# A change to a kernel

A Trainium2 kernel in raw Bass. Each change is traced through the code before it is run; then its result is given, and at the end why.

## The inputs

From the reference program:

~~~python
kernel_name = 'mk_gnn_preln_d1_gnn_r8_6d8190'
_drawn_inputs = setup_inputs
def setup_inputs(seed: int=0):
    np.random.seed(seed)
    _w = jnp.asarray
    def _rec_inputs():
        import jax
        import jax.numpy as jnp
        _gk = jax.random.key(seed)
        x = -0.0006008 + 1.001 * jax.random.normal(jax.random.fold_in(_gk, 1), (6250, 256), jnp.float32)
        _s = jax.random.randint(jax.random.fold_in(_gk, 2), (50000,), 0, 6250, jnp.int32)
        _d = jax.random.randint(jax.random.fold_in(_gk, 3), (50000,), 0, 6250, jnp.int32)
        _loop = jnp.arange(6250, dtype=jnp.int32)
        src = jnp.concatenate([_s, _d, _loop])
        dst = jnp.concatenate([_d, _s, _loop])
        _o = jnp.argsort(dst, stable=True)
        src = src[_o]
        dst = dst[_o]
        edge_attr_256 = -0.000128692 + 0.999872 * jax.random.normal(jax.random.fold_in(_gk, 12), (106250, 256), jnp.float32)
        return (x, src, dst, edge_attr_256)
    x, src, dst, edge_attr_256 = _rec_inputs()
    def _L0_gnn_setup():
        import jax, jax.numpy as jnp
        import numpy as np
        N_NODES = 1250
        N_EDGES = 20000
        D_IN = 256
        D_EDGE = 256
        D_HID = 256
        D_OUT = 256
        key = jax.random.key(seed)
        ks = jax.random.split(key, 12)
        s = 1.0 / np.sqrt(D_IN)
        se = 1.0 / np.sqrt(D_EDGE)
        sh = 1.0 / np.sqrt(D_HID)
        return {'nfeat': jax.random.normal(ks[0], (N_NODES, D_IN), dtype=jnp.float32), 'efeat': jax.random.normal(ks[1], (N_EDGES, D_EDGE), dtype=jnp.float32), 'src': jax.random.randint(ks[2], (N_EDGES,), 0, N_NODES, dtype=jnp.int32), 'dst': jax.random.randint(ks[3], (N_EDGES,), 0, N_NODES, dtype=jnp.int32), 'Wq': jax.random.uniform(ks[4], (D_IN, D_HID), jnp.float32, -s, s), 'bq': jax.random.uniform(ks[5], (D_HID,), jnp.float32, -s, s), 'Wk': jax.random.uniform(ks[6], (D_IN, D_HID), jnp.float32, -s, s), 'bk': jax.random.uniform(ks[7], (D_HID,), jnp.float32, -s, s), 'We': jax.random.uniform(ks[8], (D_EDGE, D_HID), jnp.float32, -se, se), 'be': jax.random.uniform(ks[9], (D_HID,), jnp.float32, -se, se), 'Wr': jax.random.uniform(ks[10], (D_HID, D_OUT), jnp.float32, -sh, sh), 'br': jax.random.uniform(ks[11], (D_OUT,), jnp.float32, -sh, sh)}
    _L0_gnn_all = _L0_gnn_setup()
    _L0_gnn_in = {k: v for k, v in _L0_gnn_all.items() if k in ('Wq', 'bq', 'Wk', 'bk', 'We', 'be', 'Wr', 'br')}
    del _L0_gnn_all
    return {'x': x, 'src': src, 'dst': dst, 'edge_attr_256': edge_attr_256, 'L0_gnn_Wq': _L0_gnn_in['Wq'], 'L0_gnn_bq': _L0_gnn_in['bq'], 'L0_gnn_Wk': _L0_gnn_in['Wk'], 'L0_gnn_bk': _L0_gnn_in['bk'], 'L0_gnn_We': _L0_gnn_in['We'], 'L0_gnn_be': _L0_gnn_in['be'], 'L0_gnn_Wr': _L0_gnn_in['Wr'], 'L0_gnn_br': _L0_gnn_in['br']}
def setup_inputs(seed=0):
    import zlib
    import numpy as np
    out = dict(_drawn_inputs(seed))
    spreads = {}
    factors = {'L0_gnn_br': 6.673}
    for name, (base, spread) in spreads.items():
        noise = np.random.default_rng([zlib.crc32(name.encode()), seed]).standard_normal(out[name].shape)
        drawn = base * np.exp(spread * noise) if base else spread * noise
        out[name] = jnp.asarray(drawn.astype(out[name].dtype))
    for name, factor in factors.items():
        out[name] = (out[name] * factor).astype(out[name].dtype)
    return out
~~~

## The kernel

This version passes the check below. Parts that the changes do not touch are left out, as marked.

~~~python
import numpy as np
import concourse.bass as bass
from concourse import mybir
from contextlib import ExitStack
LANES = 128
NODES = 6250
EDGES = 106250
D = 256
HALVES = D // LANES
BLOCKS = 52
ROWS = BLOCKS * LANES
TILES = 4
GROUP = TILES * LANES
GROUPS = -(-EDGES // GROUP)
UNROLL = 4
BODIES = GROUPS // UNROLL
CHUNKS = 2
GPART = GROUPS // CHUNKS
WIN = 48
PASSES = -(-NODES // WIN)
NO_NODE = -1
EPS = 1e-5
NODE_BLOCKS = 50
NODE_PAIRS = NODE_BLOCKS // 2
FIRST_PAIRS = 2
PAIR_ORDER = tuple(range(FIRST_PAIRS, NODE_PAIRS)) + tuple(range(FIRST_PAIRS))
BLOCK_ORDER = tuple(2 * v + i for v in PAIR_ORDER for i in range(2))
EDGE_PAIRS = TILES // 2
ALL_PAIRS = NODE_PAIRS + EDGE_PAIRS
ALL_BLOCKS = 2 * ALL_PAIRS
NORM_PARTS = ((0, 4), (4, 8), (8, 16), (16, 28), (28, 40), (40, NODE_BLOCKS), (NODE_BLOCKS, ALL_BLOCKS))
# ... lines 32 to 36 left out
Q_SPAN = 2 * LANES - WIN
CLEAR_AHEAD = 2
CLEAR_BODIES = NODE_BLOCKS - CLEAR_AHEAD
BR_LO = 32
# ... lines 41 to 46 left out
LEAD = 2
WARM_TURNS = 40
WARM_BETWEEN = 8
# ... lines 50 to 57 stand in the diff
OUT_SPAN = (OUT_LAG - 2) * LANES
LAST_TILES = -(-EDGES // LANES) - (GROUPS - 1) * TILES
assert 0 < LAST_TILES < TILES and (PASSES - 1) * WIN >= (OUT_BODIES + 1) * LANES
assert Q_SPAN + WIN <= CLEAR_AHEAD * LANES and CLEAR_BODIES < STATIC_BODIES and PASSES * WIN <= NODE_BLOCKS * LANES
assert BODIES % 2 == 0 and Q_BODIES % 2 == 0 and BLOCKS == BODIES and (PASSES - 1) * WIN >= OUT_BODIES * LANES and len(TAIL) < NRING
assert NODE_BLOCKS * LANES >= PASSES * WIN and Q_BODIES + 2 < STATIC_BODIES
assert STATS_AHEAD + sum(STATS_OF_PAIR) == NODE_BLOCKS
assert EMPTY_BLOCK == NODE_BLOCKS - 1 and EMPTY_BLOCK % 2 == 1 and EMPTY_STEP < NODE_PAIRS - 1
assert GROUPS % UNROLL == 0 and GROUPS % CHUNKS == 0 and PASSES * WIN <= ROWS
def gnn_program(nc, x, dst_groups, dst_lanes, src_lanes, edges, Wq, bq, Wk, bk, We, be, Wr, br, out):
# ... lines 68 to 74 left out
    x_blocks = x.rearrange("(b p) d -> b p d", p=LANES)
# ... lines 76 to 79 left out
    with ctx:
# ... lines 81 to 87 left out
        window_cols = sb("window_cols", [LANES, PASSES * WIN], I16)
        lane_wrap = sb("lane_wrap", [2 * WIN, 1], F32)
        nought = sb("nought", [LANES, 1], F32)
        lane_node = sb("lane_node", [2 * WIN, PASSES], F32)
        lane_raw = lane_node
        lane_id = sb("lane_id", [2 * WIN, 1], F32)
        src_idx = sb("src_idx", [LANES, GROUPS, TILES], I32)
        dst_idx = sb("dst_idx", [LANES, GROUPS, TILES], I32)
        rel_idx = sb("rel_idx", [LANES, GROUPS, TILES], F32)
        rel_g = sb("rel_g", [GPART, CHUNKS, GROUP], I16)
        top_g = sb("top_g", [GPART, CHUNKS], F32)
        low_g = sb("low_g", [GPART, CHUNKS], F32)
        win_g = sb("win_g", [GPART, CHUNKS], F32)
# ... lines 101 to 104 left out
        before = sb("before", [LANES, 1], F32)
        table_of = sb("table_of", [LANES, 1], F32)
        in_order = sb("in_order", [LANES, 1], F32)
        narrow = sb("narrow", [LANES, 1], F32)
# ... lines 109 to 119 left out
        br_rows = sb("br_rows", [LANES, D], F32R)
        br_high = sb("br_high", [BR_LO + 1, D], F32R)
# ... lines 122 to 137 left out
        idx = sb("idx", [LANES, 4, TILES], I32)
        q_win = sb("q_win", [2 * WIN + 2, 4, D], F32R)
        rel_row = sb("rel_row", [2 * WIN, 4, GROUP], I16)
        pick = sb("pick", [2 * WIN + 2, 2, GROUP], F32R)
        send = sb("send", [LANES, 2, TILES, WIN], F32R)
        pre = sb("pre", [LANES, 2, TILES * D], F32)
        m_hi = sb("m_hi", [LANES, 2, TILES * D], F32R)
        m_lo = sb("m_lo", [LANES, 2, TILES * D], F32R)
        x_edge = edge[:, UNROLL - 1].rearrange("p h e -> p (h e)").rearrange("p (t d) -> p t d", d=D)
        x_all = ft[:].rearrange("p h r -> p (h r)").rearrange("p (b d) -> p b d", d=D)
        out_x = pre[:, 0].rearrange("p (s d) -> p s d", d=D)
        result = pre[:, 1].rearrange("p (s d) -> p s d", d=D)
        k_out = k_rows[:, 0:2].rearrange("p s t d -> p (s t d)").rearrange("p (v n) -> p v n", n=2 * D)
        q_parts = m_hi[:].rearrange("p s (b d) -> p b s d", d=D)
        dst_g = pre[0:GPART, 0, :].bitcast(I32).rearrange("p (c e) -> p c e", c=CHUNKS)
        w_raw = k_rows[:, 2].rearrange("p t d -> p (t d)").rearrange("p (h n) -> p h n", h=HALVES)
        we_raw = k_rows[:, 3, 0:HALVES]
# ... lines 155 to 161 stand in the diff
            own = own[:].rearrange("p (a b) d -> p a (b d)", a=2)
            more = more.rearrange("p (a n) -> p a n", a=2)
            return (own[:, 0], own[:, 1], more[:, 0], more[:, 1])
        pair_hi, pair_lo = pair_ring(hT_hi, m_lo[:, 0]), pair_ring(hT_lo, m_lo[:, 1])
        body_base, ahead = win_f, spans
        gap = rel_g[0:2 * WIN, 0, :]
# ... lines 168 to 179 left out
        s_brload = sem("output_bias_loaded")
# ... lines 181 to 183 left out
        s_rel = sem("rel_stored")
        s_prep = sem("prep_step")
# ... lines 186 to 194 left out
        s_blank = sem("bias_operands_blank")
# ... lines 196 to 198 left out
        s_bhi = sem("bias_hi_ready")
        s_blo = sem("bias_lo_ready")
# ... lines 201 to 213 left out
        s_hT = sem("h_transposed")
# ... lines 215 to 232 left out
        s_edge = [sem(f"edge_loaded_{u}") for u in range(UNROLL)]
        s_row = [sem(f"rel_row_loaded_{u}") for u in range(UNROLL)]
        s_win = [sem(f"q_window_loaded_{u}") for u in range(UNROLL)]
        s_rows = [sem(f"k_rows_gathered_{u}") for u in range(UNROLL)]
# ... lines 237 to 239 left out
        s_idx = sem("idx_ready")
# ... lines 241 to 251 left out
        s_part = sem("part_ready")
        s_turn = sem("part_transposed")
        s_ft = sem("ft_added")
        s_xo = sem("out_x_loaded")
        s_xtail = sem("tail_x_loaded")
# ... lines 257 to 262 left out
        s_blank_sums = sem("sum_rows_blank")
        s_nought = sem("nought_ready")
        s_go_sp = sem("sync_may_go_on")
        def after(eng, semaphore, n):
            if isinstance(n, int) and n < 0:
                return
            eng.wait_ge(semaphore, n + 1)
        def k_stored(eng, i):
            if i < 0:
                return
            eng.wait_ge(s_kstore[i % NRING], 16 * (i // NRING + 1 + (1 if i == NODE_PAIRS - 1 else 0)))
        def one_block(blocks, b):
            if isinstance(b, int):
# ... lines 276 to 279 left out
        def visit(it, u):
            body, slot = it + u // UNROLL, u % UNROLL
            return body, slot, body * UNROLL + slot, body // BODIES, body % BODIES
        def window_start(eng, w, ps):
            if isinstance(ps, int) and ps == 0:
                return w
            return nc.s_assert_within(eng.snap(w + ps * WIN), 0, NODE_BLOCKS * LANES - WIN, skip_runtime_bounds_check_because=(
                "either there is one pass, or the window table is all zeros"))
        def passes_of(eng):
            eng.wait_ge(s_tab, 1)
            return eng.value_load(more_passes[0:1, 0:1], min_val=0, max_val=PASSES - 1) * BODIES + BODIES
        def pairs_of_passes(eng):
# ... lines 292 to 297 stand in the diff
        def k_place(i, j):
            if i == NODE_PAIRS - 1 and j == 1:
                return p_turn[:, 1, 0:D]
# ... lines 301 to 305 left out
        def _(sp):
            def load_x(c):
                first, end = NORM_PARTS[c]
                for b0, b1 in ((first + FIRST_Q, min(end + FIRST_Q, NODE_BLOCKS)), (0, end - Q_BODIES)):
                    if b0 < b1:
                        sp.dma_start(x_all[:, b0:b1, :], x_blocks[b0:b1].rearrange("b p d -> p b d"))\
                            .then_inc(s_x[c], 16)
            def load_weight(w_ap, dst, loaded):
                sp.dma_start(dst, w_ap.rearrange("(h p) n -> p h n", p=LANES)).then_inc(loaded, 16)
            for c in range(5):
# ... lines 316 to 322 stand in the diff
                v = PAIR_ORDER[i]
                if i == EMPTY_STEP:
                    after(sp, s_kcopy, 2 * i + 1)
# ... lines 326 to 337 left out
            def load_edge(it, u):
                body, slot, n, _, gb = visit(it, u)
                after(sp, s_elo, n - 4)
                g = gb * UNROLL + slot
                src = edges[g] if isinstance(g, int) else edges[bass.ds(g, 1)].rearrange("a p h e -> (a p) h e")
                sp.dma_start(edge[:, slot], src).then_inc(s_edge[slot], 16)
            for i in range(NODE_PAIRS):
                if i < NODE_PAIRS - 1:
# ... lines 346 to 350 left out
                if i == 4:
                    sp.dma_start(dst_g[:], dst_groups.rearrange("(p c) e -> p c e", c=CHUNKS)).then_inc(s_dst, 16)
# ... lines 353 to 356 left out
                if i == 8:
                    sp.dma_start(src_idx[:], src_lanes).then_inc(s_src, 16)
                if i == 10:
                    load_edge(0, 0)
                if i == 16:
# ... lines 362 to 382 stand in the diff
                after(sp, s_pick, n - 4)
                g = gb * UNROLL + slot
                sp.dma_start(rel_row[:, slot, :], rel_table[bass.ds(g, 1), :].to_broadcast([2 * WIN, GROUP]))\
                    .then_inc(s_row[slot], 16)
            def load_window(it, u):
                body, slot, n, ps, gb = visit(it, u)
                g = gb * UNROLL + slot
                w = sp.value_load(win_tab[0:1, bass.ds(g, 1)], min_val=0, max_val=NODES - WIN)
                w0 = window_start(sp, w, ps)
                after(sp, s_prod, n - 4)
                for s in range(2):
                    sp.dma_start(q_win[s * WIN:(s + 1) * WIN, slot, :].bitcast(F32),
                                 q_table[s, bass.ds(w0, WIN), :].bitcast(F32)).then_inc(s_win[slot], 16)
            def load_next_x(it):
                source = one_block(x_blocks, it + FIRST_Q)
                after(sp, s_hq, it - 1)
                sp.dma_start(xq, source).then_inc(s_xq, 16)
            def store_next_q(it):
                if isinstance(it, int):
                    target = q_blocks[:, it + FIRST_Q].rearrange("s p d -> p s d")
                else:
                    target = q_blocks[:, bass.ds(it + FIRST_Q, 1)].rearrange("s a p d -> (a p) s d")
# ... lines 405 to 426 stand in the diff
                sp.dma_start(out_x[:, 0, :], source).then_inc(s_xo, 16)
            def store_out(it):
                target = one_block(out_blocks, out_block(it))
                after(sp, s_fin, it)
                sp.dma_start(target, result[:, 0, :]).then_inc(s_out, 16)
            def loads(it):
                if not isinstance(it, int):
                    sp.wait_ge(s_qnext, (it - 2) * 16)
                elif it > 2:
                    sp.wait_ge(s_qnext, (min(it, Q_BODIES + 2) - 2) * 16)
                for u in range(UNROLL):
                    if u == 1 and (not isinstance(it, int) or it > 1):
                        store_next_q(it - 2)
                    load_edge(it, u)
                    load_row(it, u)
                    load_window(it, u)
                    if u == 2 and (not isinstance(it, int) or it < Q_BODIES):
                        load_next_x(it)
                    if u == 3:
                        if not isinstance(it, int) or it > 1:
                            store_out(it - 2)
                        load_out_x(it - 1)
            def later_loads(it):
                for u in range(UNROLL):
                    load_edge(it, u)
                    load_row(it, u)
                    load_window(it, u)
                    if u == 3:
                        store_out(it - 2)
                        load_out_x(it - 1)
# ... lines 457 to 462 stand in the diff
            with sp.Fori(STATIC_BODIES, bodies) as it:
                later_loads(it)
            store_out(bodies - 2)
            load_out_x(bodies - 1)
            store_out(bodies - 1)
            for t, b in enumerate(TAIL):
                sp.wait_ge(s_fin, bodies + t + 1)
                sp.dma_start(out_blocks[b], result[:, 1 + t, :]).then_inc(s_tail, 16)
            sp.wait_ge(s_out, bodies * 16)
            sp.sem_inc(s_go_sp, 1)
            sp.wait_ge(s_tail, 16 * len(TAIL))
        @block.gpsimd
        def _(pool):
# ... lines 476 to 481 left out
            nc.gpsimd.iota(lane_raw[:], pattern=[[WIN, PASSES]], base=0, channel_multiplier=1,
# ... lines 483 to 489 left out
            nc.gpsimd.iota(window_cols[:], pattern=[[1, PASSES * WIN]], base=0, channel_multiplier=0,
                           allow_small_or_imprecise_dtypes=True).then_inc(s_later, 1)
            def mean(part):
# ... lines 493 to 496 left out
                nc.gpsimd.tensor_scalar(m, m, -0.5, None, ALU.mult).then_inc(s_mean, 1)
            def variance(part):
# ... lines 499 to 501 left out
                link(nc.gpsimd.tensor_tensor(d, d, d, ALU.mult))
                link(nc.gpsimd.tensor_scalar(d, d, D / 4.0, None, ALU.mult))
                link(nc.gpsimd.tensor_tensor(v, stats[:, blocks, 2], stats[:, blocks, 5], ALU.add))
                link(nc.gpsimd.tensor_tensor(v, d, v, ALU.add))
                nc.gpsimd.tensor_scalar(v, v, 1.0 / D, EPS, ALU.mult, ALU.add).then_inc(s_var, 1)
            def refine(part):
                d, v, r = (norm_of(a, part) for a in (diff, var, rstd))
                pool.wait_ge(s_var, part + 1)
                pool.wait_ge(s_inv, part + 1)
                link(nc.gpsimd.tensor_tensor(d, r, r, ALU.mult))
                link(nc.gpsimd.tensor_tensor(d, d, v, ALU.mult))
                link(nc.gpsimd.tensor_scalar(d, d, -0.5, 1.5, ALU.mult, ALU.add))
                nc.gpsimd.tensor_tensor(r, r, d, ALU.mult).then_inc(s_rstd, 1)
            def later_constants():
                nc.gpsimd.memset(bias_lanes[:].bitcast(F32), 0.0).then_inc(s_blank, 1)
                nc.gpsimd.memset(br_rows[:].bitcast(F32), 0.0).then_inc(s_blank, 1)
                pool.wait_ge(s_blank, 2)
                for row in (0, BR_LO):
                    nc.gpsimd.memset(bias_lanes[row:row + 1, :].bitcast(F32), 1.0).then_inc(s_blank, 1)
                    pool.wait_ge(s_blank, 3 if row == 0 else 4)
                nc.gpsimd.iota(body_base[:], pattern=[[LANES, BODIES], [0, UNROLL]], base=0, channel_multiplier=0,
                               allow_small_or_imprecise_dtypes=True).then_inc(s_later, 1)
            def pool_centre(i):
                k = 2 * i
                pool.wait_ge(s_mean, max(p for p, f in enumerate(FIRST_PAIR) if f <= i) + 1)
                if i in (POOL_FROM, VECTOR_PAIRS.stop):
                    pool.wait_ge(s_hn0, i)
                after(pool, s_hT, i - 2)
                nc.gpsimd.tensor_scalar(hn[:, k % NRING, :], x_rows(k), at(minus_mean, k), 0.0,
                                        ALU.add, ALU.max).then_inc(s_hn0, 1)
            for part in range(3):
                mean(part)
                if part > 0:
                    refine(part - 1)
                variance(part)
            def gather_x(tiles):
                if tiles[0] == 0:
                    pool.wait_ge(s_src, 16)
                for j in tiles:
                    nc.gpsimd.indirect_dma_start(
                        out=x_edge[:, j, :], out_offset=None, in_=x,
                        in_offset=bass.IndirectOffsetOnAxis(ap=src_idx[:, 0, j:j + 1], axis=0),
                        engine_sem=s_wrote,
                    ).then_inc(s_xedge, 16)
            for i in range(POOL_FROM, NODE_PAIRS):
                if i == 8:
                    refine(2)
# ... lines 549 to 551 left out
                if i == 11:
                    refine(3)
                if i == 13:
                    mean(4)
                if i == 14:
                    variance(4)
# ... lines 558 to 566 stand in the diff
                if i == 21:
                    refine(5)
                if i == 22:
                    pool.wait_ge(s_mean, NODE_PARTS)
                    pool.wait_ge(s_rstd, NODE_PARTS)
                    nc.gpsimd.tensor_tensor(shift[:, 0:NODE_BLOCKS], minus_mean[:, 0:NODE_BLOCKS],
                                            rstd[:, 0:NODE_BLOCKS], ALU.mult).then_inc(s_shift, 1)
# ... lines 574 to 577 left out
            pool_centre(NODE_PAIRS)
            variance(NODE_PARTS)
            for i in range(NODE_PAIRS + 1, ALL_PAIRS):
                pool_centre(i)
            refine(NODE_PARTS)
            for v in range(NODE_PAIRS - NRING, NODE_PAIRS):
# ... lines 584 to 599 stand in the diff
                        engine_sem=s_wrote,
                    ).then_inc(s_rows[slot], 16)
            for u in range(1, UNROLL):
# ... lines 603 to 608 left out
            bodies = passes_of(pool)
            for it in range(1, STATIC_BODIES):
                for u in range(UNROLL):
                    gather(it, u)
            with pool.Fori(STATIC_BODIES, bodies - 1) as it:
                for u in range(UNROLL):
                    gather(it, u)
            for u in range(UNROLL):
                gather(bodies - 1, u, LAST_TILES if u == UNROLL - 1 else TILES)
        @block.scalar
        def _(act):
# ... lines 620 to 626 left out
            nc.scalar.activation(w_hi[:, :, 0:D], w_raw[:, :, 0:D], ACT.Copy).then_inc(s_wsplit, 1)
            def centre(i, j):
                k = 2 * i + j
                act.wait_ge(s_mean, max(p for p, f in enumerate(FIRST_PAIR) if f <= i) + 1)
                after(act, s_hT, i - 2)
                nc.scalar.activation(hn[:, k % NRING, :], x_rows(k), ACT.Relu,
                                     bias=at(minus_mean, k)).then_inc((s_hn0, s_hn1)[j], 1)
            def h_hi(i):
                after(act, s_hT, i)
                after(act, s_kp, i - NRING)
                nc.scalar.activation(pair_hi[i % NRING], p_turn[:, i % 2, :], ACT.Copy).then_inc(s_hhi, 1)
            def copy_k(i):
                act.wait_ge(s_rstd, max(p for p, f in enumerate(FIRST_PAIR) if f <= i) + 1)
                after(act, s_kp, i if i < NODE_PAIRS else i + 1)
                if i < NODE_PAIRS:
                    k_stored(act, i - NRING)
                elif i == NODE_PAIRS:
                    for v in range(NODE_PAIRS - NRING, NODE_PAIRS):
                        k_stored(act, v)
                if i == EMPTY_STEP:
                    nc.scalar.activation(k_out[:, i % NRING, 0:D], p_sum[:, i % 2, 0:D],
                                         ACT.Copy, scale=at(rstd, 2 * i)).then_inc(s_kcopy, 2)
                    return
                for j in range(2):
                    if i == NODE_PAIRS - 1:
                        after(act, s_kp, i + j)
                    target = (k_out[:, i % NRING, j * D:(j + 1) * D] if i < NODE_PAIRS else
                              k_rows[:, 0, 2 * (i - NODE_PAIRS) + j, :])
                    nc.scalar.activation(target, k_place(i, j),
                                         ACT.Copy, scale=at(rstd, 2 * i + j)).then_inc(s_kcopy, 1)
                    if i == NODE_PAIRS - 1:
                        after(act, s_kcopy, 2 * i + j)
                        act.dma_start(k_blocks[2 * PAIR_ORDER[i] + j], k_out[:, i % NRING, j * D:(j + 1) * D])\
                            .then_inc(s_kstore[i % NRING], 16)
            def first_q_high(v):
                after(act, s_qp, v)
                for j in range(2):
                    nc.scalar.activation(q_parts[:, 2 * v + j, 0], p_first[:, v, j], ACT.Copy,
                                         scale=at(rstd, BLOCK_ORDER.index(2 * v + j))).then_inc(s_qhi, 1)
            def copy_idx(it, u):
                _, slot, n, _, gb = visit(it, u)
                nc.scalar.copy(idx[:, slot, :], src_idx[:, bass.ds(gb * UNROLL + slot, 1), :]
                               .rearrange("p a t -> p (a t)")).then_inc(s_idx, 1)
            def edge_high(it, u):
                body, slot, n, _, _ = visit(it, u)
                act.wait_ge(s_edge[slot], 16 * (body + 1))
                after(act, s_prod, n - 2)
                nc.scalar.activation(edge_hi[:, slot % 2], edge[:, slot], ACT.Copy).then_inc(s_ehi, 1)
            for i in range(2):
                for j in range(2):
                    centre(i, j)
            deviation(0)
            for i in range(NODE_PAIRS):
                h_hi(i)
                if i > 1:
                    copy_k(i - 2)
                if i + 2 < POOL_FROM:
                    centre(i + 2, 0)
                if i + 2 < NODE_PAIRS:
                    centre(i + 2, 1)
                if i in ROOT_STEPS:
                    deviation(ROOT_STEPS.index(i))
                if i == 9:
                    act.wait_ge(s_wload, 16 * 4)
                    nc.scalar.activation(w_hi[:, :, D:2 * D], w_raw[:, :, D:2 * D], ACT.Copy).then_inc(s_wsplit, 1)
                if i == 14:
                    act.wait_ge(s_eload, 16 * 2)
                    nc.scalar.activation(we_hi[:], we_raw[:], ACT.Copy).then_inc(s_esplit, 1)
                if i == 19:
                    nc.scalar.activation(wr_hi[:], wr_raw[:], ACT.Copy).then_inc(s_rsplit, 1)
                if i == 20:
# ... lines 698 to 707 stand in the diff
                h_hi(i)
            def make_pick(it, u):
                body, slot, n, ps, _ = visit(it, u)
                act.wait_ge(s_row[slot], 16 * (body + 1))
                after(act, s_pick, n - 1)
                if not isinstance(it, int):
                    act.sem_inc(s_go_act, 1)
                nc.scalar.activation(gap[:], rel_row[:, slot, :], ACT.Abs, scale=-1.0,
                                     bias=lane_node[:, bass.ds(ps, 1)]).then_inc(s_gap, 1)
                after(act, s_gap, n)
                nc.scalar.activation(pick[0:2 * WIN, slot % 2, :], gap[:], ACT.Relu, bias=1.0, scale=-1.0)\
                    .then_inc(s_pick, 1)
# ... lines 720 to 724 left out
            def take_sum(it, u):
# ... lines 726 to 728 left out
                nc.scalar.activation(sum_rows[0:WIN, slot % 2, :], p_sum[0:WIN, 0, 0:D], ACT.Copy)\
                    .then_inc(s_part, 1)
            def ft_high(it):
                block_cols = bass.ds(out_block(it) * LANES, LANES)
                after(act, s_ft, it * UNROLL - 2)
                after(act, s_outp, it - 1)
                if not isinstance(it, int):
                    act.sem_inc(s_go_act, 1)
                nc.scalar.activation(hT_hi[:, 0, :].rearrange("p (h n) -> p h n", h=HALVES),
                                     ft[:, :, block_cols], ACT.Copy).then_inc(s_fhi, 1)
            def next_h(it):
                after(act, s_hqT, it - 1)
                act.wait_ge(s_xq, (it + 1) * 16)
                if not isinstance(it, int):
# ... lines 743 to 745 left out
            def next_h_high(it):
                after(act, s_hqT, it)
                after(act, s_qnp, it - 1)
                nc.scalar.activation(hT_hi[:, 1, :], p_next, ACT.Copy).then_inc(s_hqhi, 1)
            def next_q_high(it):
                after(act, s_qnp, it)
# ... lines 752 to 760 stand in the diff
                        next_h(it)
                    if u == 1 and q:
                        next_h_high(it)
                    if u == 3 and q:
                        next_q_high(it)
                    message_high(it, u)
# ... lines 767 to 788 stand in the diff
                steps(it, q=it < Q_BODIES)
            with act.Fori(STATIC_BODIES, bodies - 1) as it:
                steps(it)
            def tail_high(t):
                b = TAIL[t]
                nc.scalar.activation(hT_hi[:, 1 + t, :].rearrange("p (h n) -> p h n", h=HALVES),
                                     ft[:, :, b * LANES:(b + 1) * LANES], ACT.Copy).then_inc(s_fhi, 1)
            def last_steps(it):
                copy_idx(it, 3)
                edge_high(it, 2)
                message_high(it, 0)
                make_pick(it, 2)
                take_sum(it, -1)
                edge_high(it, 3)
                message_high(it, 1)
                make_pick(it, 3)
# ... lines 805 to 807 left out
                act.wait_ge(s_ft, it * UNROLL)
# ... lines 809 to 814 left out
                act.wait_ge(s_ft, it * UNROLL + UNROLL)
                act.sem_inc(s_go_act, 1)
                for t in range(1, len(TAIL)):
                    tail_high(t)
            last_steps(bodies - 1)
        @block.vector
        def _(dve):
            linked = [0]
            def link(ins):
                linked[0] += 1
                ins.then_inc(s_prep, 1)
                dve.wait_ge(s_prep, linked[0])
            def row_statistics(k):
                for c, (first, end) in enumerate(NORM_PARTS):
                    if k == first:
# ... lines 830 to 839 left out
            def vector_centre(i):
                k = 2 * i
                dve.wait_ge(s_mean, max(p for p, f in enumerate(FIRST_PAIR) if f <= i) + 1)
# ... lines 843 to 845 left out
                after(dve, s_hT, i - 2)
                nc.vector.scalar_tensor_tensor(hn[:, k % NRING, :], x_rows(k), at(minus_mean, k),
                                               nought[:].to_broadcast([LANES, D]), ALU.add, ALU.max).then_inc(s_hn0, 1)
# ... lines 849 to 853 left out
            def first_q_low(v):
                for j in range(2):
                    after(dve, s_qhi, 2 * v + j)
                    nc.vector.scalar_tensor_tensor(q_parts[:, 2 * v + j, 1], p_first[:, v, j],
                                                   at(rstd, BLOCK_ORDER.index(2 * v + j)),
                                                   q_parts[:, 2 * v + j, 0].bitcast(F32), ALU.mult, ALU.subtract)\
                        .then_inc(s_qlo, 1)
            def widest_span():
# ... lines 862 to 865 left out
                link(nc.vector.scalar_tensor_tensor(ahead[:], ranges[:, 0, :], float(NODES - WIN), body_base[:],
                                                    ALU.min, ALU.subtract))
            def order_of_windows():
                link(nc.vector.tensor_reduce(behind[:], ahead[:], axis=AX.X, op=ALU.min))
                link(nc.vector.tensor_reduce(before[:], ahead[:], axis=AX.X, op=ALU.max))
                link(nc.vector.tensor_scalar(in_order[:], behind[:], float(-OUT_SPAN), None, ALU.is_ge))
                link(nc.vector.tensor_scalar(before[:], before[:], float(Q_SPAN), None, ALU.is_le))
                link(nc.vector.tensor_tensor(in_order[:], in_order[:], before[:], ALU.mult))
                link(nc.vector.tensor_scalar(narrow[:], span[:], float(WIN - 1), None, ALU.is_le))
                link(nc.vector.tensor_tensor(narrow[:], narrow[:], in_order[:], ALU.mult))
            def window_starts():
                for starts in (win_f, win_tab):
# ... lines 878 to 895 stand in the diff
                dve.sem_inc(s_tab, 1)
            nc.vector.memset(nought[:], 0.0).then_inc(s_nought, 1)
            nc.vector.memset(sum_rows[:], 0.0).then_inc(s_blank_sums, 1)
            nc.vector.memset(pick[2 * WIN:2 * WIN + 2, :, :].bitcast(F32), 1.0).then_inc(s_pick1, 1)
# ... lines 900 to 908 left out
            for i in range(NODE_PAIRS):
# ... lines 910 to 920 left out
                if i in (16, 17):
                    link(nc.vector.tensor_reduce(low_g[:, i - 16:i - 15], dst_g[:, i - 16].bitcast(U32), axis=AX.X,
# ... lines 923 to 942 left out
                if i == 23:
                    dve.wait_ge(s_bhi, 1)
                    nc.vector.tensor_tensor(bq_lo[:], bias_raw[:, 0, :], bq_hi[:].bitcast(F32), ALU.subtract)\
                        .then_inc(s_blo, 1)
                if i == 20:
                    for k in range(NODE_BLOCKS, ALL_BLOCKS):
# ... lines 949 to 958 stand in the diff
                after(dve, s_ehi, n)
                nc.vector.tensor_tensor(edge_lo[:, slot % 2], edge[:, slot], edge_hi[:, slot % 2].bitcast(F32),
                                        ALU.subtract).then_inc(s_elo, 1)
            def make_send(it, u):
                body, slot, n, ps, gb = visit(it, u)
                after(dve, s_sum, n - 2)
                rel = rel_idx[:, bass.ds(gb * UNROLL + slot, 1), :].rearrange("p a t -> p (a t)")
                nc.vector.tensor_tensor(
                    send[:, slot % 2], rel.unsqueeze(2).to_broadcast([LANES, TILES, WIN]),
                    window_cols[:, bass.ds(ps * WIN, WIN)].unsqueeze(1).to_broadcast([LANES, TILES, WIN]),
                    ALU.is_equal).then_inc(s_send, 1)
            def add_rows(it, u, last=False):
                body, slot, n, _, _ = visit(it, u)
                tiles = LAST_TILES if last and u == UNROLL - 1 else TILES
                cols = slice(0, tiles * D)
                if not (last and u + LEAD >= UNROLL):
                    dve.wait_ge(s_wrote, TILES * (n + LEAD))
                after(dve, s_prod, n)
                if isinstance(n, int) and n == 0:
# ... lines 978 to 990 left out
            def window_of(it, u):
                _, slot, _, ps, gb = visit(it, u)
                w = dve.value_load(win_tab[0:1, bass.ds(gb * UNROLL + slot, 1)], min_val=0, max_val=NODES - WIN)
                return window_start(dve, w, ps)
            def add_sum(it, u, w0):
                _, slot, n, _, _ = visit(it, u)
                after(dve, s_turn, n)
                window = ft[:, :, bass.ds(w0, WIN)]
                turned = p_turn[:, 0, 0:D].rearrange("p (h n) -> p h n", h=HALVES)[:, :, 0:WIN]
                nc.vector.tensor_tensor(window, window, turned, ALU.add).then_inc(s_ft, 1)
            def ft_low(it):
                block_cols = bass.ds(out_block(it) * LANES, LANES)
                after(dve, s_ft, it * UNROLL - 1)
# ... lines 1004 to 1008 left out
            def finish(it):
                after(dve, s_outp, it)
                dve.wait_ge(s_xo, (it + 1) * 16)
                if not (isinstance(it, int) and it == 0):
                    dve.wait_ge(s_out, it * 16)
                nc.vector.tensor_tensor(result[:, 0, :], p_res, out_x[:, 0, :], ALU.add).then_inc(s_fin, 1)
# ... lines 1015 to 1025 left out
            def output_bias_low():
                dve.wait_ge(s_bhi, 3)
                nc.vector.tensor_tensor(br_rows[BR_LO:BR_LO + 1, :], br_raw[BR_LO:BR_LO + 1, :],
                                        br_high[BR_LO:BR_LO + 1, :].bitcast(F32), ALU.subtract).then_inc(s_blo, 1)
            def steps(it, first=False, q=False):
                for u in range(UNROLL):
                    if not (first and u < 3):
                        w0 = window_of(it, u - 3)
                    if u == 3 and isinstance(it, int) and it <= CLEAR_BODIES:
# ... lines 1035 to 1041 left out
                    if not (first and u < 3):
                        add_sum(it, u - 3, w0)
                    edge_low(it, u + 2)
                    message_low(it, u)
                    if u == 0 and isinstance(it, int) and it < CLEAR_BODIES:
# ... lines 1047 to 1052 stand in the diff
                    if u == 3 and q:
                        next_q_low(it)
                    if u == 2:
                        if not first:
# ... lines 1057 to 1060 left out
            for i in range(NODE_PAIRS, ALL_PAIRS):
                h_lo(i)
            dve.wait_ge(s_lanes, 16)
            nc.vector.tensor_tensor(rel_idx[:], dst_idx[:], win_f[:].unsqueeze(2).to_broadcast(
                [LANES, GROUPS, TILES]), ALU.subtract).then_inc(s_prep, 1)
            for u in range(2):
                edge_low(0, u)
            dve.wait_ge(s_hn0, ALL_PAIRS)
            dve.wait_ge(s_hn1, ALL_PAIRS)
            clear(0, CLEAR_AHEAD)
            dve.wait_ge(s_prep, PREP_STEPS + 1)
            bodies = passes_of(dve)
            steps(0, first=True, q=True)
            for it in range(1, STATIC_BODIES):
                steps(it, q=it < Q_BODIES)
            with dve.Fori(STATIC_BODIES, bodies - 1) as it:
                steps(it)
            def tail_low(t):
                b = TAIL[t]
                dve.wait_ge(s_fhi, bodies + t + 1)
# ... lines 1081 to 1084 left out
            def last_steps(it):
# ... lines 1086 to 1112 left out
                for t in range(1, len(TAIL)):
                    tail_low(t)
            last_steps(bodies - 1)
            dve.wait_ge(s_xtail, 16 * len(TAIL))
            for t, b in enumerate(TAIL):
                dve.wait_ge(s_outp, bodies + t + 1)
                nc.vector.tensor_tensor(result[:, 1 + t, :], p_tail[:, t, 0:D], out_x[:, 1 + t, :], ALU.add)\
                    .then_inc(s_fin, 1)
        @block.tensor
        def _(pe):
            def split_product(target, a_hi, a_lo, b_hi, b_lo, start=True, stop=True):
                for h in range(HALVES):
                    for n, (a, b) in enumerate(((a_hi, b_hi), (a_hi, b_lo), (a_lo, b_hi))):
# ... lines 1126 to 1134 left out
            def turn_h(i):
# ... lines 1136 to 1142 left out
                ins.then_inc(s_hT, 1)
            def k_product(i):
# ... lines 1145 to 1147 left out
                for j in range(1 if i == EMPTY_STEP else 2):
                    ins = split_product(k_place(i, j), turned_pair(pair_hi, i, j),
                                        turned_pair(pair_lo, i, j), wk_hi, wk_lo)
                    if i == NODE_PAIRS - 1 and j == 0:
# ... lines 1152 to 1168 left out
            for i in range(NODE_PAIRS):
                k_product(i)
                if i + 2 < NODE_PAIRS:
# ... lines 1172 to 1176 left out
            for i in range(NODE_PAIRS, ALL_PAIRS):
                turn_h(i)
            for i in range(NODE_PAIRS, ALL_PAIRS):
                k_product(i)
            turn_ident(WARM_LAST, p_turn)
            def edge_product(it, u, tiles=TILES):
                body, slot, n, _, _ = visit(it, u)
                if isinstance(n, int) and n < 2:
# ... lines 1185 to 1196 left out
            def turn_part(it, u):
# ... lines 1198 to 1200 left out
                for h in range(HALVES):
                    ins = nc.tensor.transpose(p_turn[:, 0, h * LANES:(h + 1) * LANES],
                                              sum_rows[:, slot % 2, h * LANES:(h + 1) * LANES], ident[:])
                ins.then_inc(s_turn, 1)
            def window_sum(it, u, tiles=TILES):
# ... lines 1206 to 1208 left out
                for j in range(tiles):
                    for m in (m_hi, m_lo):
                        ins = nc.tensor.matmul(p_sum[0:WIN, 0, 0:D], send[:, slot % 2, j, :],
# ... lines 1212 to 1262 left out
            bodies = pairs_of_bodies * 2
            def tail_product(t):
                pe.wait_ge(s_flo, bodies + t + 1)
# ... lines 1266 to 1317 left out
~~~

## The check

Each version is built for the chip and then run in the instruction-level simulator with its race detector on. The run must end, and the outputs must be finite and agree with the reference within bounds. A version can fail by a data race, a semaphore race, a deadlock, NaN or inf, wrong values, a read of memory that it has not written, or a refusal by the build. The simulator fills memory that was never written with NaN and refuses most reads of bytes that still belong to an earlier tile.

## Change 1, to the kernel above

~~~diff
--- before.py
+++ after.py
@@ -50,8 +50,8 @@
 WARM_LAST = 20
 EMPTY_BLOCK = -(-NODES // LANES)
 EMPTY_STEP = PAIR_ORDER.index(EMPTY_BLOCK // 2)
-FIRST_IDX = UNROLL
 STATIC_BODIES = BODIES - 2
+FIRST_IDX = STATIC_BODIES * UNROLL
 OUT_LAG = 6
 OUT_BODIES = BODIES - OUT_LAG
 TAIL = tuple(range(OUT_BODIES, -(-NODES // LANES)))
@@ -155,7 +155,7 @@
         wr_raw = k_rows[:, 3, HALVES:2 * HALVES]
         sum_rows = sb("sum_rows", [LANES, 2, D], F32)
         bias_raw = sb("bias_raw", [1, 3, D], F32)
-        br_raw = sum_rows[:, 0, :]
+        br_raw = pre[:, 1, 0:D]
         xq, hq = hn[:, 0, :], hn[:, 1, :]
         q_next = hn[:, 2:4, :].bitcast(F32R)
         def pair_ring(own, more):
@@ -292,6 +292,7 @@
             eng.wait_ge(s_tab, 1)
             return eng.value_load(more_passes[0:1, 0:1], min_val=0, max_val=PASSES - 1) * (BODIES // 2) + BODIES // 2
         SPAN_STEPS = 2 * CHUNKS + 10
+        REL_STEPS = SPAN_STEPS + 1 + CHUNKS
         PREP_STEPS = SPAN_STEPS + 4 + CHUNKS + 2
         def out_block(it):
             return (it + OUT_BODIES) % BODIES
@@ -316,7 +317,6 @@
                 load_x(c)
             for n, b_ap in enumerate((bq, bk, be)):
                 sp.dma_start(bias_raw[:, n, :], b_ap.rearrange("(a n) -> a n", a=1)).then_inc(s_wload, 16)
-            sp.wait_ge(s_blank_sums, 1)
             for row in (0, BR_LO):
                 sp.dma_start(br_raw[row:row + 1, :], br.rearrange("(a n) -> a n", a=1)).then_inc(s_brload, 16)
             def store_k(i):
@@ -362,21 +362,23 @@
                     sp.wait_ge(s_prep, 2 * CHUNKS)
                     sp.dma_start(range_table[0].rearrange("(p c) -> p c", c=CHUNKS), low_g[:]).then_inc(s_range, 16)
                     sp.dma_start(range_table[1].rearrange("(p c) -> p c", c=CHUNKS), top_g[:]).then_inc(s_range, 16)
-                if i == 17:
+                if i == 19:
                     sp.wait_ge(s_range, 32)
                     sp.dma_start(ranges[:], range_table.unsqueeze(0).to_broadcast([LANES, 2, GROUPS]))\
                         .then_inc(s_ranges, 16)
                 if i == 14:
                     sp.dma_start(dst_idx[:], dst_lanes).then_inc(s_lanes, 16)
-                if i == 19:
+                if i == 18:
                     load_edge(0, 1)
+                if i == 22:
+                    load_edge(0, 2)
                 if i == 21:
                     sp.wait_ge(s_blo, 2)
                     for n, part in enumerate((bq_hi, bq_lo)):
                         sp.dma_start(q_win[2 * WIN + n:2 * WIN + n + 1, :, :].bitcast(F32),
                                      part[:].bitcast(F32).unsqueeze(1).to_broadcast([1, UNROLL, D]))\
                             .then_inc(s_bqrow, 16)
-            sp.wait_ge(s_prep, PREP_STEPS)
+            sp.wait_ge(s_prep, REL_STEPS)
             sp.dma_start(rel_table.rearrange("(p c) e -> p c e", c=CHUNKS), rel_g[:]).then_inc(s_rel, 16)
             def load_row(it, u):
                 body, slot, n, _, gb = visit(it, u)
@@ -405,22 +407,25 @@
                 after(sp, s_qnhi, it)
                 after(sp, s_qnlo, it)
                 sp.dma_start(target.bitcast(F32), q_next.bitcast(F32)).then_inc(s_qnext, 16)
+            bodies = passes_of(sp)
             store_first_q(0)
+            sp.wait_ge(s_hT, ALL_PAIRS)
+            load_next_x(0)
+            sp.wait_ge(s_rel, 16)
+            for u in range(2):
+                load_row(0, u)
             store_first_q(1)
-            sp.wait_ge(s_rel, 16)
-            for u in range(UNROLL):
-                load_row(0, u)
-            bodies = passes_of(sp)
             sp.wait_ge(s_qfirst[0], 16 * 2)
-            for u in range(UNROLL):
+            for u in range(2):
                 load_window(0, u)
-            load_edge(0, 2)
-            sp.wait_ge(s_hT, ALL_PAIRS)
+            load_row(0, 2)
+            load_window(0, 2)
             load_edge(0, 3)
-            load_next_x(0)
-            sp.wait_ge(s_prep, PREP_STEPS)
-            for t, b in enumerate(TAIL):
-                sp.dma_start(out_x[:, 1 + t, :], x_blocks[b]).then_inc(s_xtail, 16)
+            load_row(0, 3)
+            load_window(0, 3)
+            def load_tail_x():
+                for t, b in enumerate(TAIL):
+                    sp.dma_start(out_x[:, 1 + t, :], x_blocks[b]).then_inc(s_xtail, 16)
             def load_out_x(it):
                 source = one_block(x_blocks, out_block(it))
                 after(sp, s_fin, it - 1)
@@ -457,6 +462,7 @@
             sp.wait_ge(s_qfirst[1], 16 * 2)
             for it in range(1, Q_BODIES + 2):
                 loads(it)
+            load_tail_x()
             sp.wait_ge(s_qnext, Q_BODIES * 16)
             for it in range(Q_BODIES + 2, STATIC_BODIES):
                 later_loads(it)
@@ -558,9 +564,9 @@
                     mean(5)
                     variance(5)
                 if i == 15:
+                    refine(4)
                     gather_x(range(2))
                 if i == 16:
-                    refine(4)
                     later_constants()
                 if i == 17:
                     gather_x(range(2, TILES))
@@ -584,16 +590,16 @@
                 k_stored(pool, v)
             def gather(it, u, tiles=TILES):
                 _, slot, n, _, _ = visit(it, u)
-                first = isinstance(n, int) and n < FIRST_IDX
-                if first:
+                fixed = isinstance(n, int)
+                if not fixed:
+                    after(pool, s_idx, n - FIRST_IDX)
+                elif n < UNROLL:
                     pool.wait_ge(s_src, 16)
-                else:
-                    after(pool, s_idx, n - FIRST_IDX)
                 after(pool, s_pre, n - 4)
                 if not isinstance(it, int):
                     pool.sem_inc(s_go, 1)
                 for j in range(tiles):
-                    offsets = src_idx[:, n, j:j + 1] if first else idx[:, slot, j:j + 1]
+                    offsets = src_idx[:, n, j:j + 1] if fixed else idx[:, slot, j:j + 1]
                     nc.gpsimd.indirect_dma_start(
                         out=k_rows[:, slot, j, :], out_offset=None, in_=k_table,
                         in_offset=bass.IndirectOffsetOnAxis(ap=offsets, axis=0),
@@ -698,10 +704,11 @@
                     act.wait_ge(s_bias, 2)
                     nc.scalar.activation(bq_hi[:], bias_raw[:, 0, :], ACT.Copy).then_inc(s_bhi, 1)
             copy_k(NODE_PAIRS - 2)
-            for i in range(NODE_PAIRS, ALL_PAIRS):
+            centre(NODE_PAIRS, 1)
+            copy_k(NODE_PAIRS - 1)
+            for i in range(NODE_PAIRS + 1, ALL_PAIRS):
                 centre(i, 1)
             deviation(NODE_PARTS)
-            copy_k(NODE_PAIRS - 1)
             for v in range(FIRST_PAIRS):
                 first_q_high(v)
             for i in range(NODE_PAIRS, ALL_PAIRS):
@@ -752,9 +759,15 @@
                 if not (isinstance(it, int) and it == 0):
                     act.wait_ge(s_qnext, it * 16)
                 nc.scalar.activation(q_next[:, 0, :], p_next, ACT.Copy).then_inc(s_qnhi, 1)
+            def output_bias_high():
+                act.wait_ge(s_brload, 16 * 2)
+                act.wait_ge(s_blank, 4)
+                nc.scalar.activation(br_rows[0:1, :], br_raw[0:1, :], ACT.Copy).then_inc(s_bhi, 1)
+                nc.scalar.activation(br_high[BR_LO:BR_LO + 1, :], br_raw[BR_LO:BR_LO + 1, :], ACT.Copy)\
+                    .then_inc(s_bhi, 1)
             def steps(it, first=False, q=False):
                 for u in range(UNROLL):
-                    if not first:
+                    if not isinstance(it, int) or it * UNROLL + u + 3 >= FIRST_IDX:
                         copy_idx(it, u + 3)
                     edge_high(it, u + 2)
                     if u == 0 and q:
@@ -767,22 +780,18 @@
                     make_pick(it, u + 2)
                     if not (first and u < 1):
                         take_sum(it, u - 1)
+                    if first and u == 2:
+                        output_bias_high()
                     if u == 1:
                         ft_high(it)
-            edge_high(0, 0)
+            for u in range(2):
+                edge_high(0, u)
+            make_pick(0, 0)
             for i in range(NODE_PAIRS, ALL_PAIRS):
                 copy_k(i)
-            edge_high(0, 1)
-            for u in range(2):
-                make_pick(0, u)
-            act.wait_ge(s_brload, 16 * 2)
-            act.wait_ge(s_blank, 4)
-            nc.scalar.activation(br_rows[0:1, :], br_raw[0:1, :], ACT.Copy).then_inc(s_bhi, 1)
-            nc.scalar.activation(br_high[BR_LO:BR_LO + 1, :], br_raw[BR_LO:BR_LO + 1, :], ACT.Copy).then_inc(s_bhi, 1)
+            make_pick(0, 1)
             act.wait_ge(s_shift, 1)
             act.wait_ge(s_src, 16)
-            for u in range(FIRST_IDX, FIRST_IDX + 3):
-                copy_idx(0, u)
             bodies = passes_of(act)
             steps(0, first=True, q=True)
             for it in range(1, STATIC_BODIES):
@@ -878,18 +887,20 @@
                     nc.vector.scalar_tensor_tensor(starts[:], ranges[:, 0, :], float(NODES - WIN),
                                                    narrow[:].to_broadcast([LANES, GROUPS]),
                                                    ALU.min, ALU.mult).then_inc(s_prep, 1)
-                nc.vector.scalar_tensor_tensor(win_g[:], low_g[:], float(NODES - WIN),
-                                               narrow[0:GPART, :].to_broadcast([GPART, CHUNKS]),
-                                               ALU.min, ALU.mult).then_inc(s_prep, 1)
                 nc.vector.tensor_scalar(more_passes[:], narrow[:], float(1 - PASSES), float(PASSES - 1),
                                         ALU.mult, ALU.add).then_inc(s_prep, 1)
                 nc.vector.tensor_scalar(lane_wrap[:], lane_id[:], float(WIN), float(WIN), ALU.is_ge, ALU.mult)\
                     .then_inc(s_prep, 1)
+            def group_starts():
+                nc.vector.scalar_tensor_tensor(win_g[:], low_g[:], float(NODES - WIN),
+                                               narrow[0:GPART, :].to_broadcast([GPART, CHUNKS]),
+                                               ALU.min, ALU.mult).then_inc(s_prep, 1)
             def group_nodes(c):
-                dve.wait_ge(s_prep, SPAN_STEPS + 5)
+                dve.wait_ge(s_prep, SPAN_STEPS + 1)
                 nc.vector.tensor_tensor(rel_g[:, c, :], dst_g[:, c, :], win_g[:, c:c + 1].to_broadcast([GPART, GROUP]),
                                         ALU.subtract).then_inc(s_prep, 1)
             def window_table():
+                dve.wait_ge(s_prep, PREP_STEPS - 1)
                 nc.vector.tensor_tensor(lane_node[:], lane_raw[:], lane_wrap[:].to_broadcast([2 * WIN, PASSES]),
                                         ALU.subtract).then_inc(s_prep, 1)
                 dve.wait_ge(s_prep, PREP_STEPS)
@@ -949,10 +960,11 @@
                         row_statistics(k)
             widest_span()
             order_of_windows()
+            group_starts()
+            for c in range(CHUNKS):
+                group_nodes(c)
             inverse(NODE_PARTS)
             window_starts()
-            for c in range(CHUNKS):
-                group_nodes(c)
             window_table()
             def edge_low(it, u):
                 body, slot, n, _, _ = visit(it, u)
@@ -1047,6 +1059,7 @@
                         clear(it + CLEAR_AHEAD)
                     if u == 0 and first:
                         dve.wait_ge(s_unused, 1)
+                    if u == 3 and first:
                         output_bias_low()
                     if u == 1 and q:
                         next_h_low(it)
~~~

### Trace

1. The diff in order.
- `FIRST_IDX` goes from 4 to `STATIC_BODIES * UNROLL`.
- `br_raw` moves from `sum_rows[:, 0, :]` to `pre[:, 1, 0:D]`, and sync's wait on `s_blank_sums` goes.
- `REL_STEPS` is added; the `rel_table` store waits for it instead of `PREP_STEPS`.
- Sync: the `ranges` load moves to i 19, edge 1 to 18, edge 2 to 22. `passes_of(sp)`, `load_next_x(0)`, rows and windows are reordered. Tail x loads move after the body loop that ends at `Q_BODIES + 1`.
- Pool: `refine(4)` moves from step 16 to 15; gathers with static n take offsets from `src_idx`.
- Scalar: `copy_k(24)` moves before `centre(26, 1)`; the br split moves into body 0 at u=2; `copy_idx` is skipped below n=200; `make_pick(0,0)` comes before `copy_k(25)`.
- Vector: `group_starts` and `group_nodes` run before `inverse(NODE_PARTS)`; `output_bias_low` moves from u=0 to u=3.

2. Constants. GROUPS = ceil(106250/512) = 208, BODIES = 52, STATIC_BODIES = 50, FIRST_IDX = 200, defined after STATIC_BODIES. PASSES = 131, GPART = 104, SPAN_STEPS = 14, REL_STEPS = 17, PREP_STEPS = 22.

3. Do the `s_prep` counts still hit their marks? The reductions give 4 and `order_of_windows` gives 7 links; SPAN_STEPS leaves 3 for `widest_span`, so 14. Now win_g gives 15, the two `rel_g` writes 16 and 17. `window_starts` adds two starts, `more_passes` and `lane_wrap`: 21. `window_table` waits `PREP_STEPS - 1` = 21, writes `lane_node` (22), waits 22. `rel_idx` makes 23, which is `PREP_STEPS + 1`. `group_nodes` waits `SPAN_STEPS + 1` = 15, the win_g write.

4. Does `inverse(NODE_PARTS)` use `link`, whose counter ignores the three plain increments now before it? Its body is left out. The old total was 14+5+2+1 = 22 with no room for an increment from it, and `group_nodes` waited exactly 19. So it adds nothing to `s_prep`, and the stale counter is never consulted.

5. `rel_g` store at 17: both chunks are complete, since all increments come from one strict FIFO engine. That wait also ends the reads of `dst_g` (`pre[0:104, 0, :]`), so `load_out_x(0)` in `loads(1)`, and the tail loads into `pre[:, 0, 256:1024]`, come later than them.

6. `make_pick` reads `lane_node`, which is step 22. Formerly the row chain carried PREP_STEPS; now it carries only 17. Can scalar read it too early? `make_pick(0,0)` waits `s_row[0]`; `load_row(0,0)` is issued after `bodies = passes_of(sp)`, whose `eng.wait_ge(s_tab, 1)` is met by `dve.sem_inc(s_tab, 1)` after `dve.wait_ge(s_prep, PREP_STEPS)`. That ordering carries over. `gap` aliases `rel_g[0:96, 0]`; sync waits `s_rel` 16 before the row load, so the store has finished reading it.

7. Sync cycle? `passes_of(sp)` needs dve's table, which needs `ranges` (sync i=19, already issued), scalar `deviation` and pool `variance(NODE_PARTS)`. Scalar now does `copy_k(24)` first: it needs `s_kp` from `k_product(24)`, `s_rstd` 6 from `refine(5)` at pool 21, and `k_stored(act, 20)`, stored in sync's earlier loop. PE issues `k_product(24)` before `turn_h(25)`. Nothing there needs `s_tab` or `centre(26,1)`.

8. `load_next_x(0)` writes `hn[:, 0]` after `sp.wait_ge(s_hT, ALL_PAIRS)`, so all transposes of hn are complete. `load_edge(0,3)` overwrites `x_edge` after the same wait. `load_edge(0,2)` at i=22 writes slot 2; the printed alias `x_edge` is slot 3 only.

9. Windows: `load_window(0, u)` follows `s_qfirst[0]` 32, q rows 0 to 255. Q_SPAN + WIN = 208+48 = 256, so body 0 stays inside. `store_first_q(1)` now follows rows 0 and 1, which need only `s_rel`. The old window loads did not wait for `s_qfirst[1]` either; `loads(1)` still follows its wait. What guards `m_hi` against the first `message_high` is left out.

10. `make_pick(0,0)` before `copy_k(25)`: the row chain needs `s_hT` 27, and `h_hi(25)`, `h_hi(26)` are already issued by scalar. Neither row nor pick needs `copy_k(25)`. `edge_high(0,1)` needs edge 1, loaded at i=18.

11. Indices. Pool: it=0..49 gives n=1..199, all from `src_idx[:, n, j]`, present after `s_src`. In the Fori n starts at 200 and waits `s_idx` ≥ 1. Scalar: body 49, u=0 gives 199, skipped; u=1,2,3 copy 200, 201, 202. Fori it=50 copies 203..206; at its last trip it=bodies-2, u=3 copies 4(bodies-1)+2, and `last_steps` copies slot 3. Copy k sets `s_idx` to k-199, matching `n - 200 + 1`. Slot reuse: the copy of n comes at step n-3, after `message_high` of n-4, whose gather had to end.

12. `br_raw` in `pre[:, 1, 0:256]`: written by two one-row DMAs, rows 0 and 32, and only those rows are read, after `s_brload` 32. `dst_g` is `pre[:, 0]`, so disjoint. `result[:, 0]` is the same memory: can `finish(0)` overwrite it before the reads? Vector waits `s_bhi` 3 in `output_bias_low` in body 0, which covers both scalar reads. The first output store comes after `s_fin`.

13. Removed `s_blank_sums` wait. Its memset still must precede scalar's `take_sum(0,0)`, which waits on PE's window sum, which needs vector's `send`, issued long after the memset on the FIFO. The semaphore chain carries the order without `s_brload`.

14. Does u=3 for `output_bias_low` create a cycle? Scalar does the high part at the end of u=2, after `take_sum(0,1)`; vector waits at u=3 after `message_low(0,3)`, so scalar needs nothing of vector past that point. PE's wait on the br operands is left out: were it before the edge product of (0,3), PE and vector would wait on each other. `finish` appears tied to the `if not first` branch, which suggests a later place, but no printed line decides it.

15. `refine(4)` at pool 15 waits `s_var` 5 (set at step 14) and `s_inv` 5. That inverse needs scalar's `deviation(4)` at an unprinted ROOT_STEPS entry. With the entry at 14 or less, pair 14's h is already centred and it runs. The entry is not printed, so this stays a possible hang, not a finding.

16. Weighing. No race, count error or bad operand follows from the printed lines. The riskiest new access is scalar's read of `lane_node`, closed by `passes_of(sp)` before `load_row`. Residual doubt rests on deadlock at the unseen ROOT_STEPS and PE bias placement. The forecast is a pass.

Verdict before the run: it passes the check (chance of passing: 77 in 100).

### Result

The version passed the check. It also gave the right result on a Trainium2 chip.

## Why change 1 passed

A near version failed with a data race:

~~~text
RaceCondition: Single-core race (core 0)
WRITE(sum_rows) without proper synchronization with prior op READ(sum_rows) which is DVE instruction #155, but this WRITE is only synchronized with DVE instructions through #150.
Prior Instruction I-12778 : DVE TensorTensor wait:S[bias_hi_ready]>=3 out=[dt.float32r@br_rows_set+8192:[[256, 1], [1, 256]]] in=[dt.float32@sum_rows_set+16384:[[512, 1], [1, 256]], dt.float32@br_high_set+8192:[[256, 1], [1, 256]]] op=AluOpType.subtract  update:S[bias_lo_ready]++1
[cut]
~~~

From that version to this one:

~~~diff
--- before.py
+++ after.py
@@ -156,5 +156,5 @@
         sum_rows = sb("sum_rows", [LANES, 2, D], F32)
         bias_raw = sb("bias_raw", [1, 3, D], F32)
-        br_raw = sum_rows[:, 0, :]
+        br_raw = pre[:, 1, 0:D]
         xq, hq = hn[:, 0, :], hn[:, 1, :]
         q_next = hn[:, 2:4, :].bitcast(F32R)
@@ -318,5 +318,4 @@
             for n, b_ap in enumerate((bq, bk, be)):
                 sp.dma_start(bias_raw[:, n, :], b_ap.rearrange("(a n) -> a n", a=1)).then_inc(s_wload, 16)
-            sp.wait_ge(s_blank_sums, 1)
             for row in (0, BR_LO):
                 sp.dma_start(br_raw[row:row + 1, :], br.rearrange("(a n) -> a n", a=1)).then_inc(s_brload, 16)
~~~

The place most easily broken is the raw output bias, now read inside body 0. Scalar's `output_bias_high()` runs at u=2 and vector's `output_bias_low()` at u=3. By then `take_sum` has begun writing `sum_rows[0:WIN, slot % 2, :]`. WIN is 48, so rows 0 and 32 lie inside that write, and slots 0 and 2 both use half 0.

`br_raw = pre[:, 1, 0:D]` takes the bias out of that memory. The near version kept `br_raw = sum_rows[:, 0, :]`. Its message names the vector subtract (DVE #155) as the prior READ and a WRITE(sum_rows) synchronized only through #150. The writer is not named; it is likely scalar's `take_sum(0, 2)` at u=3. By the code, `take_sum(0, 0)` at u=1 would also have overwritten the bias before scalar read it at u=2; no run shows those values.

In the earlier passing kernel the alias was likely safe because scalar split the bias before `steps`, and vector took its part at u=0.

The new place is reused as `result[:, 0, :]`. Vector's `dve.wait_ge(s_bhi, 3)` covers both scalar reads. The dropped `s_blank_sums` wait guarded only the old alias. The deciding rule, that a write must be ordered after the prior read, comes from the message.

The trace in hindsight. Step 12 decided it: the bias's new home, the separate `dst_g` half, and, for both scalar reads, the `s_bhi` wait before `finish(0)`. Step 13 closed the removed wait. 

The trace never asked what the move was for, so it missed that `take_sum` writes rows 0 to 47 of the old place before and during the new reads.

Step 9 left the guard of `m_hi` to unprinted lines. Step 14 left PE's wait on the bias operands open, and step 15 the `ROOT_STEPS` entry for `deviation(4)`. The result settles the last two as no deadlock and the first as no reported race. Steps 4 and 7 also leaned on left-out lines, step 4 by a count from the old total of 22.

To carry over. When the reads of a value staged in borrowed memory move later, list every writer of those bytes up to the new last read, and check that each is ordered after it or that the value has moved elsewhere.
